# A change to a kernel

A Trainium2 kernel in Tile for eight cores. Each change is traced through the code before it is run; then its result is given, and at the end why.

## The inputs

From the reference program:

~~~python
kernel_name = 'mk_seq_preln_d1_jaxref_r8_d7b363'
_drawn_inputs = setup_float32
def setup_float32(seed: int=0):
    np.random.seed(seed)
    _w = jnp.asarray
    def _L0_attn_setup():
        import jax, jax.numpy as jnp
        import numpy as np
        NUM_HEADS = 16
        DIM = 128
        key = jax.random.key(0)
        kx, kwq, kbq, kwk, kbk = jax.random.split(key, 5)
        B, N, C = (2, 256, DIM)
        s = 1.0 / np.sqrt(C)
        return {'x': jax.random.normal(kx, (B, N, C), dtype=jnp.float32), 'Wq': jax.random.normal(kwq, (C, C), dtype=jnp.float32) * s, 'bq': jax.random.normal(kbq, (C,), dtype=jnp.float32) * 0.01, 'Wk': jax.random.normal(kwk, (C, C), dtype=jnp.float32) * s, 'bk': jax.random.normal(kbk, (C,), dtype=jnp.float32) * 0.01}
    _L0_attn_in = _L0_attn_setup()
    def _L0_ffn_setup():
        import jax, jax.numpy as jnp
        import numpy as np
        D_MODEL = 128
        N_EXPERTS = 8
        TOP_K = 2
        FFN_HIDDEN = 4 * D_MODEL
        key = jax.random.key(0)
        ks = jax.random.split(key, 6)
        def xavier(k, shape):
            fan_in, fan_out = (shape[-2], shape[-1])
            lim = jnp.sqrt(6.0 / (fan_in + fan_out))
            return jax.random.uniform(k, shape, jnp.float32, -lim, lim)
        x = jax.random.normal(ks[0], (4, 256, D_MODEL), jnp.float32)
        w_gate = xavier(ks[1], (N_EXPERTS, D_MODEL))
        W1 = xavier(ks[2], (N_EXPERTS, D_MODEL, FFN_HIDDEN))
        b1 = jnp.zeros((N_EXPERTS, FFN_HIDDEN), jnp.float32)
        W2 = xavier(ks[3], (N_EXPERTS, FFN_HIDDEN, D_MODEL))
        b2 = jnp.zeros((N_EXPERTS, D_MODEL), jnp.float32)
        return {'x': x, 'w_gate': w_gate, 'W1': W1, 'b1': b1, 'W2': W2, 'b2': b2}
    _L0_ffn_in = _L0_ffn_setup()
    _d = {'L0_attn_x': _L0_attn_in['x'], 'L0_attn_Wq': _L0_attn_in['Wq'], 'L0_attn_bq': _L0_attn_in['bq'], 'L0_attn_Wk': _L0_attn_in['Wk'], 'L0_attn_bk': _L0_attn_in['bk'], 'L0_ffn_w_gate': _L0_ffn_in['w_gate'], 'L0_ffn_W1': _L0_ffn_in['W1'], 'L0_ffn_b1': _L0_ffn_in['b1'], 'L0_ffn_W2': _L0_ffn_in['W2'], 'L0_ffn_b2': _L0_ffn_in['b2']}
    _x0 = _d['L0_attn_x']
    _d['L0_attn_x'] = jax.random.normal(jax.random.fold_in(jax.random.key(0), 1), (4, 512, 128), dtype=_x0.dtype)
    del _x0
    return _d
def setup_float32(seed=0):
    import zlib
    import numpy as np
    out = dict(_drawn_inputs(seed))
    spreads = {'L0_ffn_b1': (0.0, 0.1), 'L0_ffn_b2': (0.0, 0.1)}
    factors = {'L0_attn_bq': 37.686, 'L0_attn_bk': 3.684}
    for name, (base, spread) in spreads.items():
        noise = np.random.default_rng([zlib.crc32(name.encode()), seed]).standard_normal(out[name].shape)
        drawn = base * np.exp(spread * noise) if base else spread * noise
        out[name] = jnp.asarray(drawn.astype(out[name].dtype))
    for name, factor in factors.items():
        out[name] = (out[name] * factor).astype(out[name].dtype)
    return out
def setup_inputs():
    return {k: jnp.asarray(v).astype(jnp.bfloat16) for k, v in setup_float32(0).items()}
~~~

## The kernel

This version passes the check below.

~~~python
import numpy as np
import ml_dtypes
from concourse import mybir, bass
AF = mybir.ActivationFunctionType
ALU = mybir.AluOpType
AX = mybir.AxisListType
BF = mybir.dt.bfloat16
F32 = mybir.dt.float32
I32 = mybir.dt.int32
SCALE = 128.0 ** -0.5
EPS = 1e-5
def input_shard_spec():
    return {"L0_attn_x": (("core_a", "core_b"), None, None)}
def kernel(tc, ins, outs):
    nc = tc.nc
    out = outs[0]
    with (
        tc.sbuf_pool(name="cst", bufs=1) as cst,
        tc.sbuf_pool(name="wk", bufs=2) as wk,
        tc.psum_pool(name="ps_s", bufs=2) as ps_s,
        tc.psum_pool(name="ps_a", bufs=2) as ps_a,
        tc.psum_pool(name="ps_m", bufs=2) as ps_m,
    ):
        x_sb = cst.tile([128, 2, 2, 128], BF, name="x_sb")
        nc.sync.dma_start(out=x_sb[:], in_=ins["L0_attn_x"][0].rearrange("(h p t) d -> p h t d", h=2, t=2))
        half = nc.vector.partition_id() % 2
        c128 = np.zeros((128, 132), np.float32)
        c128[:, :128] = np.eye(128)
        for j in range(4):
            c128[:, 128 + j] = ((np.arange(128) % 32) // 8 == j)
        c_dr = nc.inline_tensor(c128.astype(ml_dtypes.bfloat16), name="c_ident")
        cb = cst.tile([128, 132], BF, name="cb")
        nc.scalar.dma_start(out=cb[:], in_=c_dr[:, :])
        ident = cb[:, 0:128]
        wkq = cst.tile([128, 2, 128], BF, name="wkq")
        nc.sync.dma_start(out=wkq[:, 0, :], in_=ins["L0_attn_Wk"][:, :])
        nc.scalar.dma_start(out=wkq[:, 1, :], in_=ins["L0_attn_Wq"][:, :])
        brow = cst.tile([1, 2, 128], BF, name="brow")
        nc.gpsimd.dma_start(out=brow[:, 0, :], in_=ins["L0_attn_bk"][:].unsqueeze(0))
        nc.gpsimd.dma_start(out=brow[:, 1, :], in_=ins["L0_attn_bq"][:].unsqueeze(0))
        wg = cst.tile([8, 128], BF, name="wg")
        nc.gpsimd.dma_start(out=wg[:], in_=ins["L0_ffn_w_gate"][:, :])
        w1 = cst.tile([128, 8, 512], BF, name="w1")
        nc.sync.dma_start(out=w1[:], in_=ins["L0_ffn_W1"].rearrange("e d h -> d e h"))
        w2 = cst.tile([128, 8, 4, 128], BF, name="w2")
        nc.sync.dma_start(out=w2[:], in_=ins["L0_ffn_W2"].rearrange("e (p c) d -> p e c d", c=4))
        b1t = cst.tile([128, 2, 512], BF, name="b1t")
        nc.gpsimd.dma_start(out=b1t[0:128:32, :, :], in_=ins["L0_ffn_b1"].rearrange("(s g) h -> g s h", g=4))
        b2r = cst.tile([1, 1024], BF, name="b2r")
        nc.gpsimd.dma_start(out=b2r[:], in_=ins["L0_ffn_b2"][:, :].flatten().unsqueeze(0))
        nc.scalar.preload_act_table_set("natural_log_exp_and_others")
        ones = cst.tile([128, 128], BF, name="ones")
        nc.vector.memset(ones[:], 1.0)
        epst = cst.tile([128, 1], F32, name="epst")
        nc.vector.memset(epst[:], EPS)
        tri = cst.tile([128, 8, 8], F32, name="tri")
        nc.gpsimd.memset(tri[:], 0.0)
        for e in range(1, 8):
            nc.gpsimd.memset(tri[:, e, 0:e], 1.0)
        en = cst.tile([128, 8], F32, name="en")
        nc.gpsimd.memset(en[:], float(np.exp(1.0)))
        mhalf = cst.tile([128, 1], F32, name="mhalf")
        nc.gpsimd.memset(mhalf[:], -0.5)
        mskf = cst.tile([128, 4], F32, name="mskf")
        nc.vector.tensor_copy(mskf[:], cb[:, 128:132])
        kT = cst.tile([128, 4, 128], BF, name="kT")
        vaug = cst.tile([128, 4, 16, 10], BF, name="vaug")
        nc.gpsimd.memset(vaug[:, :, :, 8:10], 1.0)
        qm = cst.tile([128, 2, 4, 128], BF, name="qm")
        xown = cst.tile([128, 2, 128], BF, name="xown")
        wgT = cst.tile([128, 8], BF, name="wgT")
        pt = ps_m.tile([128, 8], BF, name="m")
        nc.tensor.transpose(pt[:], wg[:], ident[0:8, 0:8])
        nc.vector.tensor_copy(wgT[:], pt[:])
        def ln1_tile(i):
            hsel = half if i < 2 else 1 - half
            t = i % 2
            xs = x_sb[:, bass.ds(hsel, 1), t, :].squeeze(1)
            st = wk.tile([128, 6], F32, name="st")
            mv = wk.tile([128, 2], F32, name="mv")
            nc.vector.bn_stats(st[:], xs)
            nc.vector.bn_aggr(mv[:], st[:])
            lg = wk.tile([128, 1], F32, name="lg")
            nc.scalar.activation(lg[:], mv[:, 1:2], AF.Ln, bias=epst[:])
            rs = wk.tile([128, 1], F32, name="rs")
            nc.scalar.activation(rs[:], lg[:], AF.Exp, scale=-0.5)
            xn = wk.tile([128, 128], BF, name="xn")
            nc.vector.tensor_scalar(xn[:], xs, mv[:, 0:1], rs[:], op0=ALU.subtract, op1=ALU.mult)
            p = ps_m.tile([128, 128], BF, name="m")
            nc.tensor.transpose(p[:], xn[:], ident)
            xnT = wk.tile([128, 128], BF, name="xnT")
            nc.vector.tensor_copy(xnT[:], p[:])
            pq = ps_m.tile([128, 3, 128], F32, name="m")
            nc.tensor.matmul(pq[:, 0, :], lhsT=brow[:, 0, :], rhs=ones[0:1, :], start=True, stop=False, skip_group_check=True)
            nc.tensor.matmul(pq[:, 0, :], lhsT=wkq[:, 0, :], rhs=xnT[:], start=False, stop=True, skip_group_check=True)
            if i < 2:
                nc.tensor.matmul(pq[:, 1, :], lhsT=brow[:, 1, :], rhs=ones[0:1, :], start=False, stop=False, skip_group_check=True)
                nc.tensor.matmul(pq[:, 1, :], lhsT=wkq[:, 1, :], rhs=xnT[:], start=False, stop=True, skip_group_check=True)
            nc.tensor.matmul(pq[:, 2, :], lhsT=ones[0:1, :], rhs=brow[:, 0, :], start=False, stop=False, skip_group_check=True)
            nc.tensor.matmul(pq[:, 2, :], lhsT=xnT[:], rhs=wkq[:, 0, :], start=False, stop=True, skip_group_check=True)
            nc.vector.tensor_copy(kT[:, i, :], pq[:, 0, :])
            if i < 2:
                for j in range(4):
                    nc.vector.tensor_scalar(qm[:, t, j, :], pq[:, 1, :], mskf[:, j:j + 1], None, op0=ALU.mult)
            nc.vector.tensor_copy(vaug[:, i, :, 0:8], pq[:, 2, :].rearrange("p (h d) -> p h d", d=8))
            if i < 2:
                nc.vector.tensor_copy(xown[:, t, :], xs)
        for i in range(4):
            ln1_tile(i)
        def attention(t):
            av = ps_a.tile([128, 16, 10], F32, name="acc")
            first = True
            for kc in range(4):
                for gp in range(2):
                    s = ps_s.tile([128, 2, 4, 128], F32, name="s")
                    for g2 in range(2):
                        g = 2 * gp + g2
                        nc.tensor.matmul(
                            s[:, g2, :, :], lhsT=kT[32 * g:32 * g + 32, kc, :], rhs=qm[32 * g:32 * g + 32, t, :, :],
                            start=True, stop=True, skip_group_check=True)
                    p = wk.tile([128, 8, 128], BF, name="p")
                    nc.scalar.activation(p[:], s[:].rearrange("p a b c -> p (a b) c"), AF.Exp, scale=SCALE)
                    for hh in range(8):
                        h = gp * 8 + hh
                        nc.tensor.matmul(av[:, h, 0:9], lhsT=p[:, hh, :], rhs=vaug[:, kc, h, 0:9],
                                         start=first, stop=(kc == 3), skip_group_check=True)
                        first = False
            return av
        def post_attention(t, av):
            rc = wk.tile([128, 16], F32, name="rc")
            nc.vector.reciprocal(rc[:], av[:, :, 8])
            x2 = wk.tile([128, 128], F32, name="x2")
            nc.vector.tensor_tensor(out=x2[:].rearrange("p (h d) -> p h d", d=8), in0=av[:, :, 0:8],
                                    in1=rc[:].unsqueeze(2).to_broadcast([128, 16, 8]), op=ALU.mult)
            nc.vector.tensor_tensor(out=x2[:], in0=x2[:], in1=xown[:, t, :], op=ALU.add)
            st = wk.tile([128, 6], F32, name="st2")
            mv = wk.tile([128, 2], F32, name="mv2")
            nc.vector.bn_stats(st[:], x2[:])
            nc.vector.bn_aggr(mv[:], st[:])
            ve = wk.tile([128, 1], F32, name="ve2")
            nc.vector.tensor_scalar(ve[:], mv[:, 1:2], EPS, None, op0=ALU.add)
            rs = wk.tile([128, 1], F32, name="rs2")
            nc.gpsimd.tensor_tensor(out=rs[:], in0=ve[:], in1=mhalf[:], op=ALU.pow)
            xn = wk.tile([128, 128], BF, name="xn2")
            nc.vector.tensor_scalar(xn[:], x2[:], mv[:, 0:1], rs[:], op0=ALU.subtract, op1=ALU.mult)
            p = ps_m.tile([128, 128], BF, name="m")
            nc.tensor.transpose(p[:], xn[:], ident)
            xnT = wk.tile([128, 128], BF, name="xn2T")
            nc.vector.tensor_copy(xnT[:], p[:])
            lgp = ps_m.tile([128, 8], F32, name="m")
            nc.tensor.matmul(lgp[:], lhsT=xnT[:], rhs=wgT[:], start=True, stop=True, skip_group_check=True)
            lg = wk.tile([128, 8], F32, name="lg2")
            nc.vector.tensor_copy(lg[:], lgp[:])
            mx = wk.tile([128, 1], F32, name="mx")
            nc.vector.reduce_max(mx[:], lg[:], axis=AX.X)
            ls = wk.tile([128, 8], F32, name="ls")
            nc.vector.tensor_scalar(ls[:], lg[:], mx[:], None, op0=ALU.subtract)
            ex = wk.tile([128, 8], F32, name="ex")
            nc.gpsimd.tensor_tensor(out=ex[:], in0=en[:], in1=ls[:], op=ALU.pow)
            sm = wk.tile([128, 1], F32, name="sm")
            nc.vector.reduce_sum(sm[:], ex[:], axis=AX.X)
            rsm = wk.tile([128, 1], F32, name="rsm")
            nc.vector.reciprocal(rsm[:], sm[:])
            lj = lg[:].unsqueeze(1).to_broadcast([128, 8, 8])
            le = lg[:].unsqueeze(2).to_broadcast([128, 8, 8])
            gt = wk.tile([128, 8, 8], F32, name="gt")
            nc.vector.tensor_tensor(out=gt[:], in0=lj, in1=le, op=ALU.is_gt)
            eq = wk.tile([128, 8, 8], F32, name="eq")
            nc.vector.tensor_tensor(out=eq[:], in0=lj, in1=le, op=ALU.is_equal)
            nc.vector.tensor_tensor(out=eq[:], in0=eq[:], in1=tri[:], op=ALU.mult)
            nc.vector.tensor_tensor(out=gt[:], in0=gt[:], in1=eq[:], op=ALU.add)
            rk = wk.tile([128, 8], F32, name="rk")
            nc.vector.reduce_sum(rk[:], gt[:], axis=AX.X)
            cw = wk.tile([128, 8], F32, name="cw")
            nc.vector.tensor_scalar(cw[:], rk[:], 1.5, rsm[:], op0=ALU.is_lt, op1=ALU.mult)
            nc.vector.tensor_tensor(out=cw[:], in0=cw[:], in1=ex[:], op=ALU.mult)
            return x2, xnT, cw
        mine = cst.tile([128, 2, 128], BF, name="mine")
        every = cst.tile([128, 8, 2, 128], BF, name="every")
        def ffn(t, x2, xnT, cw):
            acc = x2
            for eh in range(2):
                y = ps_a.tile([128, 4, 128], F32, name="acc")
                nc.tensor.matmul(y[:].rearrange("p e d -> p (e d)"), lhsT=ones[0:1, :], rhs=b2r[0:1, eh * 512:eh * 512 + 512],
                                 start=True, stop=False, skip_group_check=True)
                for ep in range(2):
                    hps = ps_s.tile([128, 2, 4, 128], F32, name="s")
                    for e2 in range(2):
                        e = eh * 4 + ep * 2 + e2
                        g, sl = e % 4, e // 4
                        for c in range(4):
                            nc.tensor.matmul(hps[:, e2, c, :], lhsT=b1t[32 * g:32 * g + 1, sl, c::4], rhs=ones[32 * g:32 * g + 1, :],
                                             start=(c == 0), stop=False, skip_group_check=True)
                    for e2 in range(2):
                        e = eh * 4 + ep * 2 + e2
                        for c in range(4):
                            nc.tensor.matmul(hps[:, e2, c, :], lhsT=w1[:, e, c::4], rhs=xnT[:],
                                             start=False, stop=True, skip_group_check=True)
                    ge = wk.tile([128, 8, 128], BF, name="ge")
                    nc.scalar.activation(ge[:], hps[:].rearrange("p a b c -> p (a b) c"), AF.Gelu)
                    for e2 in range(2):
                        e = eh * 4 + ep * 2 + e2
                        for c in range(4):
                            nc.tensor.matmul(y[:, ep * 2 + e2, :], lhsT=ge[:, e2 * 4 + c, :], rhs=w2[:, e, c, :],
                                             start=False, stop=(c == 3), skip_group_check=True)
                for e4 in range(4):
                    e = eh * 4 + e4
                    last = e == 7
                    nacc = mine[:, t, :] if last else wk.tile([128, 128], F32, name="accs")[:]
                    nc.vector.scalar_tensor_tensor(out=nacc, in0=y[:, e4, :], scalar=cw[:, e:e + 1], in1=acc[:] if acc is x2 else acc,
                                                   op0=ALU.mult, op1=ALU.add)
                    acc = nacc
        avA = attention(0)
        rA = post_attention(0, avA)
        avB = attention(1)
        nc.scalar.preload_act_table(AF.Gelu)
        rB = post_attention(1, avB)
        ffn(0, *rA)
        ffn(1, *rB)
        with tc.collective(replica_groups=[list(range(8))], shared_outs=[every[:]], sems=1) as cc:
            (recv,) = cc.sems
            cc.remote_dma_broadcast_einops(every[:].rearrange("p r t d -> p r (t d)"), mine[:].rearrange("p t d -> p (t d)"),
                                           remote_sem=recv, repeat="R p f -> S p R f")
            cc.wait_inc(recv, 16, acquire=[every[:]])
        nc.sync.dma_start(out=out.rearrange("b (h p t) d -> p (b h) t d", h=2, t=2), in_=every[:])
~~~

## The check

Each version is built for the chip and then run in the instruction-level simulator with its race detector on. The run must end, and the outputs must be finite and agree with the reference within bounds. A version can fail by a data race, a semaphore race, a deadlock, NaN or inf, wrong values, a read of memory that it has not written, or a refusal by the build. The simulator fills memory that was never written with NaN and refuses most reads of bytes that still belong to an earlier tile. Tile gives a tile its slot at its first write; tiles of one tag take their slots in the order in which the code first writes them, while other ready work may be reordered; a deadlock over slots is found when the kernel is built.

## Change 1, to the kernel above

~~~diff
--- before.py
+++ after.py
@@ -4,9 +4,9 @@
 AF = mybir.ActivationFunctionType
 ALU = mybir.AluOpType
 AX = mybir.AxisListType
+ET = mybir.EngineType
 BF = mybir.dt.bfloat16
 F32 = mybir.dt.float32
-I32 = mybir.dt.int32
 SCALE = 128.0 ** -0.5
 EPS = 1e-5
 def input_shard_spec():
@@ -21,205 +21,327 @@
         tc.psum_pool(name="ps_a", bufs=2) as ps_a,
         tc.psum_pool(name="ps_m", bufs=2) as ps_m,
     ):
-        x_sb = cst.tile([128, 2, 2, 128], BF, name="x_sb")
-        nc.sync.dma_start(out=x_sb[:], in_=ins["L0_attn_x"][0].rearrange("(h p t) d -> p h t d", h=2, t=2))
-        half = nc.vector.partition_id() % 2
-        c128 = np.zeros((128, 132), np.float32)
-        c128[:, :128] = np.eye(128)
-        for j in range(4):
-            c128[:, 128 + j] = ((np.arange(128) % 32) // 8 == j)
-        c_dr = nc.inline_tensor(c128.astype(ml_dtypes.bfloat16), name="c_ident")
-        cb = cst.tile([128, 132], BF, name="cb")
-        nc.scalar.dma_start(out=cb[:], in_=c_dr[:, :])
-        ident = cb[:, 0:128]
-        wkq = cst.tile([128, 2, 128], BF, name="wkq")
-        nc.sync.dma_start(out=wkq[:, 0, :], in_=ins["L0_attn_Wk"][:, :])
-        nc.scalar.dma_start(out=wkq[:, 1, :], in_=ins["L0_attn_Wq"][:, :])
-        brow = cst.tile([1, 2, 128], BF, name="brow")
-        nc.gpsimd.dma_start(out=brow[:, 0, :], in_=ins["L0_attn_bk"][:].unsqueeze(0))
-        nc.gpsimd.dma_start(out=brow[:, 1, :], in_=ins["L0_attn_bq"][:].unsqueeze(0))
-        wg = cst.tile([8, 128], BF, name="wg")
-        nc.gpsimd.dma_start(out=wg[:], in_=ins["L0_ffn_w_gate"][:, :])
-        w1 = cst.tile([128, 8, 512], BF, name="w1")
-        nc.sync.dma_start(out=w1[:], in_=ins["L0_ffn_W1"].rearrange("e d h -> d e h"))
-        w2 = cst.tile([128, 8, 4, 128], BF, name="w2")
-        nc.sync.dma_start(out=w2[:], in_=ins["L0_ffn_W2"].rearrange("e (p c) d -> p e c d", c=4))
-        b1t = cst.tile([128, 2, 512], BF, name="b1t")
-        nc.gpsimd.dma_start(out=b1t[0:128:32, :, :], in_=ins["L0_ffn_b1"].rearrange("(s g) h -> g s h", g=4))
-        b2r = cst.tile([1, 1024], BF, name="b2r")
-        nc.gpsimd.dma_start(out=b2r[:], in_=ins["L0_ffn_b2"][:, :].flatten().unsqueeze(0))
-        nc.scalar.preload_act_table_set("natural_log_exp_and_others")
-        ones = cst.tile([128, 128], BF, name="ones")
-        nc.vector.memset(ones[:], 1.0)
-        epst = cst.tile([128, 1], F32, name="epst")
-        nc.vector.memset(epst[:], EPS)
-        tri = cst.tile([128, 8, 8], F32, name="tri")
-        nc.gpsimd.memset(tri[:], 0.0)
-        for e in range(1, 8):
-            nc.gpsimd.memset(tri[:, e, 0:e], 1.0)
-        en = cst.tile([128, 8], F32, name="en")
-        nc.gpsimd.memset(en[:], float(np.exp(1.0)))
-        mhalf = cst.tile([128, 1], F32, name="mhalf")
-        nc.gpsimd.memset(mhalf[:], -0.5)
-        mskf = cst.tile([128, 4], F32, name="mskf")
-        nc.vector.tensor_copy(mskf[:], cb[:, 128:132])
-        kT = cst.tile([128, 4, 128], BF, name="kT")
-        vaug = cst.tile([128, 4, 16, 10], BF, name="vaug")
-        nc.gpsimd.memset(vaug[:, :, :, 8:10], 1.0)
-        qm = cst.tile([128, 2, 4, 128], BF, name="qm")
-        xown = cst.tile([128, 2, 128], BF, name="xown")
-        wgT = cst.tile([128, 8], BF, name="wgT")
-        pt = ps_m.tile([128, 8], BF, name="m")
-        nc.tensor.transpose(pt[:], wg[:], ident[0:8, 0:8])
-        nc.vector.tensor_copy(wgT[:], pt[:])
-        def ln1_tile(i):
-            hsel = half if i < 2 else 1 - half
-            t = i % 2
-            xs = x_sb[:, bass.ds(hsel, 1), t, :].squeeze(1)
-            st = wk.tile([128, 6], F32, name="st")
-            mv = wk.tile([128, 2], F32, name="mv")
-            nc.vector.bn_stats(st[:], xs)
-            nc.vector.bn_aggr(mv[:], st[:])
-            lg = wk.tile([128, 1], F32, name="lg")
-            nc.scalar.activation(lg[:], mv[:, 1:2], AF.Ln, bias=epst[:])
-            rs = wk.tile([128, 1], F32, name="rs")
-            nc.scalar.activation(rs[:], lg[:], AF.Exp, scale=-0.5)
-            xn = wk.tile([128, 128], BF, name="xn")
-            nc.vector.tensor_scalar(xn[:], xs, mv[:, 0:1], rs[:], op0=ALU.subtract, op1=ALU.mult)
-            p = ps_m.tile([128, 128], BF, name="m")
-            nc.tensor.transpose(p[:], xn[:], ident)
-            xnT = wk.tile([128, 128], BF, name="xnT")
-            nc.vector.tensor_copy(xnT[:], p[:])
-            pq = ps_m.tile([128, 3, 128], F32, name="m")
-            nc.tensor.matmul(pq[:, 0, :], lhsT=brow[:, 0, :], rhs=ones[0:1, :], start=True, stop=False, skip_group_check=True)
-            nc.tensor.matmul(pq[:, 0, :], lhsT=wkq[:, 0, :], rhs=xnT[:], start=False, stop=True, skip_group_check=True)
-            if i < 2:
-                nc.tensor.matmul(pq[:, 1, :], lhsT=brow[:, 1, :], rhs=ones[0:1, :], start=False, stop=False, skip_group_check=True)
-                nc.tensor.matmul(pq[:, 1, :], lhsT=wkq[:, 1, :], rhs=xnT[:], start=False, stop=True, skip_group_check=True)
-            nc.tensor.matmul(pq[:, 2, :], lhsT=ones[0:1, :], rhs=brow[:, 0, :], start=False, stop=False, skip_group_check=True)
-            nc.tensor.matmul(pq[:, 2, :], lhsT=xnT[:], rhs=wkq[:, 0, :], start=False, stop=True, skip_group_check=True)
-            nc.vector.tensor_copy(kT[:, i, :], pq[:, 0, :])
-            if i < 2:
+        everyA = cst.tile([128, 8, 128], BF, name="everyA")
+        everyB = cst.tile([128, 8, 128], BF, name="everyB")
+        mineA = cst.tile([128, 128], BF, name="mineA")
+        mineB = cst.tile([128, 128], BF, name="mineB")
+        with tc.manual_schedule(engines={ET.PE, ET.Activation, ET.DVE, ET.Pool, ET.SP}):
+            half = nc.vector.snap(nc.vector.partition_id() % 2)
+            halfp = nc.gpsimd.snap(nc.gpsimd.partition_id() % 2)
+            x_sb = cst.tile([128, 2, 2, 128], BF, name="x_sb")
+            nc.sync.dma_start(out=x_sb[:], in_=ins["L0_attn_x"][0].rearrange("(h p t) d -> p h t d", h=2, t=2))
+            nc.scalar.preload_act_table_set("natural_log_exp_and_others")
+            wkq = cst.tile([128, 2, 128], BF, name="wkq")
+            nc.scalar.dma_start(out=wkq[:, 1, :], in_=ins["L0_attn_Wq"][:, :])
+            c_dr = nc.inline_tensor(np.eye(128, dtype=np.float32).astype(ml_dtypes.bfloat16), name="c_ident")
+            ident = cst.tile([128, 128], BF, name="ident")
+            nc.sync.dma_start(out=ident[:], in_=c_dr[:, :])
+            nc.sync.dma_start(out=wkq[:, 0, :], in_=ins["L0_attn_Wk"][:, :])
+            m4 = np.zeros((4, 128), np.float32)
+            for j in range(4):
+                m4[j] = ((np.arange(128) % 32) // 8 == j)
+            m4_dr = nc.inline_tensor(m4.astype(ml_dtypes.bfloat16), name="c_m4")
+            bq4 = cst.tile([4, 2, 128], BF, name="bq4")
+            nc.scalar.dma_start(out=bq4[:, 0, :], in_=ins["L0_attn_bq"][:].unsqueeze(0).to_broadcast([4, 128]))
+            nc.sync.dma_start(out=bq4[:, 1, :], in_=m4_dr[:, :])
+            bkr = cst.tile([1, 128], BF, name="bkr")
+            nc.sync.dma_start(out=bkr[:], in_=ins["L0_attn_bk"][:].unsqueeze(0))
+            wg = cst.tile([8, 128], BF, name="wg")
+            nc.sync.dma_start(out=wg[:], in_=ins["L0_ffn_w_gate"][:, :])
+            b2t = cst.tile([8, 128], BF, name="b2t")
+            nc.sync.dma_start(out=b2t[:], in_=ins["L0_ffn_b2"][:, :])
+            b1r = cst.tile([64, 128], BF, name="b1r")
+            for r in range(2):
+                nc.sync.dma_start(out=b1r[32 * r:32 * r + 32, :], in_=ins["L0_ffn_b1"].rearrange("e (c p) -> (e c) p", c=4))
+            w1 = cst.tile([128, 8, 512], BF, name="w1")
+            nc.sync.dma_start(out=w1[:], in_=ins["L0_ffn_W1"].rearrange("e d h -> d e h"))
+            w2 = cst.tile([128, 8, 4, 128], BF, name="w2")
+            nc.sync.dma_start(out=w2[:], in_=ins["L0_ffn_W2"].rearrange("e (c p) d -> p e c d", c=4))
+            ones = cst.tile([1, 512], BF, name="ones")
+            nc.vector.memset(ones[:], 1.0)
+            epst = cst.tile([128, 1], F32, name="epst")
+            nc.vector.memset(epst[:], EPS)
+            kT = cst.tile([128, 4, 128], BF, name="kT")
+            vaug = cst.tile([128, 4, 16, 10], BF, name="vaug")
+            qm = cst.tile([128, 2, 4, 128], BF, name="qm")
+            xown = cst.tile([128, 2, 128], BF, name="xown")
+            wqm = cst.tile([128, 4, 4, 32], BF, name="wqm")
+            nc.gpsimd.memset(wqm[:], 0.0)
+            for j in range(4):
+                nc.gpsimd.tensor_copy(wqm[:, j, :, 8 * j:8 * j + 8],
+                                      wkq[:, 1, :].rearrange("p (g c) -> p g c", g=4)[:, :, 8 * j:8 * j + 8])
+            bqm = cst.tile([4, 128], BF, name="bqm")
+            nc.gpsimd.tensor_tensor(out=bqm[:], in0=bq4[:, 0, :], in1=bq4[:, 1, :], op=ALU.mult)
+            nc.gpsimd.memset(vaug[:, :, :, 8:10], 1.0)
+            def xs_v(i):
+                return x_sb[:, bass.ds(half if i < 2 else 1 - half, 1), i % 2, :].squeeze(1)
+            def xs_g(i):
+                return x_sb[:, bass.ds(halfp if i < 2 else 1 - halfp, 1), i % 2, :].squeeze(1)
+            st = cst.tile([128, 4, 6], F32, name="st")
+            mv = cst.tile([128, 4, 2], F32, name="mv")
+            lg = cst.tile([128, 4], F32, name="lg")
+            rs = cst.tile([128, 4], F32, name="rs")
+            xn = cst.tile([128, 4, 128], BF, name="xn")
+            xnT = cst.tile([128, 4, 128], BF, name="xnT")
+            nc.vector.bn_stats(st[:, 0, :], xs_v(0))
+            nc.vector.bn_stats(st[:, 1, :], xs_v(1))
+            nc.vector.bn_aggr(mv[:, 0, :], st[:, 0, :])
+            nc.scalar.activation(lg[:, 0:1], mv[:, 0, 1:2], AF.Ln, bias=epst[:])
+            nc.scalar.activation(rs[:, 0:1], lg[:, 0:1], AF.Exp, scale=-0.5)
+            nc.vector.bn_stats(st[:, 2, :], xs_v(2))
+            nc.vector.bn_stats(st[:, 3, :], xs_v(3))
+            for i in range(1, 4):
+                nc.vector.bn_aggr(mv[:, i, :], st[:, i, :])
+            nc.scalar.activation(lg[:, 1:4], mv[:, 1:4, 1], AF.Ln, bias=epst[:])
+            nc.scalar.activation(rs[:, 1:4], lg[:, 1:4], AF.Exp, scale=-0.5)
+            nc.vector.tensor_scalar(xn[:, 0, :], xs_v(0), mv[:, 0, 0:1], rs[:, 0:1], op0=ALU.subtract, op1=ALU.mult)
+            for i in range(1, 4):
+                eng = nc.vector if i == 1 else nc.gpsimd
+                eng.tensor_scalar(xn[:, i, :], (xs_v if i == 1 else xs_g)(i), mv[:, i, 0:1], rs[:, i:i + 1], op0=ALU.subtract, op1=ALU.mult)
+            nc.gpsimd.tensor_copy(xown[:, 0, :], xs_g(0))
+            nc.gpsimd.tensor_copy(xown[:, 1, :], xs_g(1))
+            def q_bias(pq):
+                nc.tensor.matmul(pq[:].rearrange("p j n -> p (j n)"), lhsT=bqm[:], rhs=ident[0:4, 0:4].unsqueeze(2).to_broadcast([4, 4, 128]),
+                                 start=True, stop=False, skip_group_check=True)
+            def q_proj(pq, t):
                 for j in range(4):
-                    nc.vector.tensor_scalar(qm[:, t, j, :], pq[:, 1, :], mskf[:, j:j + 1], None, op0=ALU.mult)
-            nc.vector.tensor_copy(vaug[:, i, :, 0:8], pq[:, 2, :].rearrange("p (h d) -> p h d", d=8))
-            if i < 2:
-                nc.vector.tensor_copy(xown[:, t, :], xs)
-        for i in range(4):
-            ln1_tile(i)
-        def attention(t):
-            av = ps_a.tile([128, 16, 10], F32, name="acc")
-            first = True
-            for kc in range(4):
-                for gp in range(2):
-                    s = ps_s.tile([128, 2, 4, 128], F32, name="s")
-                    for g2 in range(2):
-                        g = 2 * gp + g2
-                        nc.tensor.matmul(
-                            s[:, g2, :, :], lhsT=kT[32 * g:32 * g + 32, kc, :], rhs=qm[32 * g:32 * g + 32, t, :, :],
-                            start=True, stop=True, skip_group_check=True)
-                    p = wk.tile([128, 8, 128], BF, name="p")
-                    nc.scalar.activation(p[:], s[:].rearrange("p a b c -> p (a b) c"), AF.Exp, scale=SCALE)
-                    for hh in range(8):
-                        h = gp * 8 + hh
-                        nc.tensor.matmul(av[:, h, 0:9], lhsT=p[:, hh, :], rhs=vaug[:, kc, h, 0:9],
-                                         start=first, stop=(kc == 3), skip_group_check=True)
-                        first = False
-            return av
-        def post_attention(t, av):
-            rc = wk.tile([128, 16], F32, name="rc")
-            nc.vector.reciprocal(rc[:], av[:, :, 8])
-            x2 = wk.tile([128, 128], F32, name="x2")
-            nc.vector.tensor_tensor(out=x2[:].rearrange("p (h d) -> p h d", d=8), in0=av[:, :, 0:8],
-                                    in1=rc[:].unsqueeze(2).to_broadcast([128, 16, 8]), op=ALU.mult)
-            nc.vector.tensor_tensor(out=x2[:], in0=x2[:], in1=xown[:, t, :], op=ALU.add)
-            st = wk.tile([128, 6], F32, name="st2")
-            mv = wk.tile([128, 2], F32, name="mv2")
-            nc.vector.bn_stats(st[:], x2[:])
-            nc.vector.bn_aggr(mv[:], st[:])
-            ve = wk.tile([128, 1], F32, name="ve2")
-            nc.vector.tensor_scalar(ve[:], mv[:, 1:2], EPS, None, op0=ALU.add)
-            rs = wk.tile([128, 1], F32, name="rs2")
-            nc.gpsimd.tensor_tensor(out=rs[:], in0=ve[:], in1=mhalf[:], op=ALU.pow)
-            xn = wk.tile([128, 128], BF, name="xn2")
-            nc.vector.tensor_scalar(xn[:], x2[:], mv[:, 0:1], rs[:], op0=ALU.subtract, op1=ALU.mult)
-            p = ps_m.tile([128, 128], BF, name="m")
-            nc.tensor.transpose(p[:], xn[:], ident)
-            xnT = wk.tile([128, 128], BF, name="xn2T")
-            nc.vector.tensor_copy(xnT[:], p[:])
-            lgp = ps_m.tile([128, 8], F32, name="m")
-            nc.tensor.matmul(lgp[:], lhsT=xnT[:], rhs=wgT[:], start=True, stop=True, skip_group_check=True)
-            lg = wk.tile([128, 8], F32, name="lg2")
-            nc.vector.tensor_copy(lg[:], lgp[:])
-            mx = wk.tile([128, 1], F32, name="mx")
-            nc.vector.reduce_max(mx[:], lg[:], axis=AX.X)
-            ls = wk.tile([128, 8], F32, name="ls")
-            nc.vector.tensor_scalar(ls[:], lg[:], mx[:], None, op0=ALU.subtract)
-            ex = wk.tile([128, 8], F32, name="ex")
-            nc.gpsimd.tensor_tensor(out=ex[:], in0=en[:], in1=ls[:], op=ALU.pow)
-            sm = wk.tile([128, 1], F32, name="sm")
-            nc.vector.reduce_sum(sm[:], ex[:], axis=AX.X)
-            rsm = wk.tile([128, 1], F32, name="rsm")
-            nc.vector.reciprocal(rsm[:], sm[:])
-            lj = lg[:].unsqueeze(1).to_broadcast([128, 8, 8])
-            le = lg[:].unsqueeze(2).to_broadcast([128, 8, 8])
-            gt = wk.tile([128, 8, 8], F32, name="gt")
-            nc.vector.tensor_tensor(out=gt[:], in0=lj, in1=le, op=ALU.is_gt)
-            eq = wk.tile([128, 8, 8], F32, name="eq")
-            nc.vector.tensor_tensor(out=eq[:], in0=lj, in1=le, op=ALU.is_equal)
-            nc.vector.tensor_tensor(out=eq[:], in0=eq[:], in1=tri[:], op=ALU.mult)
-            nc.vector.tensor_tensor(out=gt[:], in0=gt[:], in1=eq[:], op=ALU.add)
-            rk = wk.tile([128, 8], F32, name="rk")
-            nc.vector.reduce_sum(rk[:], gt[:], axis=AX.X)
-            cw = wk.tile([128, 8], F32, name="cw")
-            nc.vector.tensor_scalar(cw[:], rk[:], 1.5, rsm[:], op0=ALU.is_lt, op1=ALU.mult)
-            nc.vector.tensor_tensor(out=cw[:], in0=cw[:], in1=ex[:], op=ALU.mult)
-            return x2, xnT, cw
-        mine = cst.tile([128, 2, 128], BF, name="mine")
-        every = cst.tile([128, 8, 2, 128], BF, name="every")
-        def ffn(t, x2, xnT, cw):
-            acc = x2
-            for eh in range(2):
-                y = ps_a.tile([128, 4, 128], F32, name="acc")
-                nc.tensor.matmul(y[:].rearrange("p e d -> p (e d)"), lhsT=ones[0:1, :], rhs=b2r[0:1, eh * 512:eh * 512 + 512],
+                    nc.tensor.matmul(pq[:, j, :], lhsT=wqm[:, j, :, :].rearrange("p g c -> p (g c)"), rhs=xnT[:, t, :],
+                                     start=False, stop=True, skip_group_check=True)
+            pt0 = ps_m.tile([128, 128], BF, name="m")
+            nc.tensor.transpose(pt0[:], xn[:, 0, :], ident[:])
+            nc.vector.tensor_copy(xnT[:, 0, :], pt0[:])
+            pq = ps_a.tile([128, 4, 128], F32, name="acc")
+            q_bias(pq)
+            pk = ps_m.tile([128, 2, 128], F32, name="m")
+            nc.tensor.matmul(pk[:, 0, :], lhsT=bkr[:], rhs=ones[0:1, 0:128], start=True, stop=False, skip_group_check=True)
+            nc.tensor.matmul(pk[:, 1, :], lhsT=ones[0:1, 0:128], rhs=bkr[:], start=False, stop=False, skip_group_check=True)
+            nc.tensor.matmul(pk[:, 0, :], lhsT=wkq[:, 0, :], rhs=xnT[:, 0, :], start=False, stop=True, skip_group_check=True)
+            q_proj(pq, 0)
+            nc.tensor.matmul(pk[:, 1, :], lhsT=xnT[:, 0, :], rhs=wkq[:, 0, :], start=False, stop=True, skip_group_check=True)
+            nc.vector.tensor_copy(kT[:, 0, :], pk[:, 0, :])
+            nc.vector.tensor_copy(qm[:, 0, 0:2, :], pq[:, 0:2, :])
+            nc.scalar.activation(qm[:, 0, 2:4, :], pq[:, 2:4, :], AF.Copy)
+            nc.vector.tensor_copy(vaug[:, 0, :, 0:8], pk[:, 1, :].rearrange("p (h d) -> p h d", d=8))
+            def rest_T():
+                pt = ps_m.tile([128, 3, 128], BF, name="m")
+                for i in range(1, 4):
+                    nc.tensor.transpose(pt[:, i - 1, :], xn[:, i, :], ident[:])
+                nc.vector.tensor_copy(xnT[:, 1:4, :], pt[:])
+            def rest_K():
+                p = ps_m.tile([128, 3, 128], F32, name="m")
+                pf = p[:].rearrange("p a b -> p (a b)")
+                nc.tensor.matmul(pf, lhsT=bkr[:], rhs=ones[0:1, 0:384], start=True, stop=False, skip_group_check=True)
+                nc.tensor.matmul(pf, lhsT=wkq[:, 0, :], rhs=xnT[:, 1:4, :].rearrange("p a b -> p (a b)"), start=False, stop=True, skip_group_check=True)
+                nc.vector.tensor_copy(kT[:, 1:4, :], p[:])
+            def rest_V():
+                p = ps_m.tile([128, 3, 128], F32, name="m")
+                nc.tensor.matmul(p[:], lhsT=ones[0:1, 0:128], rhs=bkr[:].unsqueeze(1).to_broadcast([1, 3, 128]),
                                  start=True, stop=False, skip_group_check=True)
-                for ep in range(2):
-                    hps = ps_s.tile([128, 2, 4, 128], F32, name="s")
-                    for e2 in range(2):
-                        e = eh * 4 + ep * 2 + e2
-                        g, sl = e % 4, e // 4
-                        for c in range(4):
-                            nc.tensor.matmul(hps[:, e2, c, :], lhsT=b1t[32 * g:32 * g + 1, sl, c::4], rhs=ones[32 * g:32 * g + 1, :],
-                                             start=(c == 0), stop=False, skip_group_check=True)
-                    for e2 in range(2):
-                        e = eh * 4 + ep * 2 + e2
-                        for c in range(4):
-                            nc.tensor.matmul(hps[:, e2, c, :], lhsT=w1[:, e, c::4], rhs=xnT[:],
-                                             start=False, stop=True, skip_group_check=True)
-                    ge = wk.tile([128, 8, 128], BF, name="ge")
-                    nc.scalar.activation(ge[:], hps[:].rearrange("p a b c -> p (a b) c"), AF.Gelu)
-                    for e2 in range(2):
-                        e = eh * 4 + ep * 2 + e2
-                        for c in range(4):
-                            nc.tensor.matmul(y[:, ep * 2 + e2, :], lhsT=ge[:, e2 * 4 + c, :], rhs=w2[:, e, c, :],
-                                             start=False, stop=(c == 3), skip_group_check=True)
-                for e4 in range(4):
-                    e = eh * 4 + e4
-                    last = e == 7
-                    nacc = mine[:, t, :] if last else wk.tile([128, 128], F32, name="accs")[:]
-                    nc.vector.scalar_tensor_tensor(out=nacc, in0=y[:, e4, :], scalar=cw[:, e:e + 1], in1=acc[:] if acc is x2 else acc,
-                                                   op0=ALU.mult, op1=ALU.add)
-                    acc = nacc
-        avA = attention(0)
-        rA = post_attention(0, avA)
-        avB = attention(1)
-        nc.scalar.preload_act_table(AF.Gelu)
-        rB = post_attention(1, avB)
-        ffn(0, *rA)
-        ffn(1, *rB)
-        with tc.collective(replica_groups=[list(range(8))], shared_outs=[every[:]], sems=1) as cc:
-            (recv,) = cc.sems
-            cc.remote_dma_broadcast_einops(every[:].rearrange("p r t d -> p r (t d)"), mine[:].rearrange("p t d -> p (t d)"),
-                                           remote_sem=recv, repeat="R p f -> S p R f")
-            cc.wait_inc(recv, 16, acquire=[every[:]])
-        nc.sync.dma_start(out=out.rearrange("b (h p t) d -> p (b h) t d", h=2, t=2), in_=every[:])
+                for i in range(1, 4):
+                    nc.tensor.matmul(p[:, i - 1, :], lhsT=xnT[:, i, :], rhs=wkq[:, 0, :], start=False, stop=True, skip_group_check=True)
+                for i in range(1, 4):
+                    nc.vector.tensor_copy(vaug[:, i, :, 0:8], p[:, i - 1, :].rearrange("p (h d) -> p h d", d=8))
+            def q_B():
+                p = ps_m.tile([128, 4, 128], F32, name="m")
+                q_bias(p)
+                q_proj(p, 1)
+                nc.vector.tensor_copy(qm[:, 1, :, :], p[:])
+            tri = cst.tile([128, 8, 8], F32, name="tri")
+            en = cst.tile([128, 8], F32, name="en")
+            wgT = cst.tile([128, 8], BF, name="wgT")
+            def late_const():
+                nc.gpsimd.memset(tri[:], 0.0)
+                for e in range(1, 8):
+                    nc.gpsimd.memset(tri[:, e, 0:e], 1.0)
+                nc.gpsimd.memset(en[:], float(np.exp(1.0)))
+                pt = ps_m.tile([128, 8], BF, name="m")
+                nc.tensor.transpose(pt[:], wg[:], ident[0:8, 0:8])
+                nc.vector.tensor_copy(wgT[:], pt[:])
+            batches = [(t, kc, gp) for t in range(2) for kc in range(4) for gp in range(2)]
+            stiles, ptiles, av = {}, {}, {}
+            def emit_S(i):
+                t, kc, gp = batches[i]
+                s = ps_s.tile([128, 2, 4, 128], F32, name="s")
+                for g2 in range(2):
+                    g = 2 * gp + g2
+                    nc.tensor.matmul(s[:, g2, :, :], lhsT=kT[32 * g:32 * g + 32, kc, :], rhs=qm[32 * g:32 * g + 32, t, :, :],
+                                     start=True, stop=True, skip_group_check=True)
+                stiles[i] = s
+            def emit_exp(i):
+                s = stiles[i]
+                p = wk.tile([128, 8, 128], BF, name="p")
+                nc.scalar.activation(p[:], s[:].rearrange("p a b c -> p (a b) c"), AF.Exp, scale=SCALE)
+                ptiles[i] = p
+            def emit_AV(i):
+                t, kc, gp = batches[i]
+                if kc == 0 and gp == 0:
+                    av[t] = ps_a.tile([128, 16, 10], F32, name="acc")
+                a, p = av[t], ptiles[i]
+                for hh in range(8):
+                    h = gp * 8 + hh
+                    nc.tensor.matmul(a[:, h, 0:9], lhsT=p[:, hh, :], rhs=vaug[:, kc, h, 0:9],
+                                     start=(kc == 0 and h == 0), stop=(kc == 3), skip_group_check=True)
+            R = {}
+            def post1(t):
+                rc = wk.tile([128, 16], F32, name="rc")
+                nc.vector.reciprocal(rc[:], av[t][:, :, 8])
+                x2 = wk.tile([128, 128], F32, name="x2")
+                nc.vector.tensor_tensor(out=x2[:].rearrange("p (h d) -> p h d", d=8), in0=av[t][:, :, 0:8],
+                                        in1=rc[:].unsqueeze(2).to_broadcast([128, 16, 8]), op=ALU.mult)
+                nc.vector.tensor_tensor(out=x2[:], in0=x2[:], in1=xown[:, t, :], op=ALU.add)
+                st2 = wk.tile([128, 6], F32, name="st2")
+                mv2 = wk.tile([128, 2], F32, name="mv2")
+                nc.vector.bn_stats(st2[:], x2[:])
+                nc.vector.bn_aggr(mv2[:], st2[:])
+                rs2 = wk.tile([128, 1], F32, name="rs2")
+                nc.gpsimd.tensor_scalar(rs2[:], mv2[:, 1:2], EPS, -0.5, op0=ALU.add, op1=ALU.pow)
+                xn2 = wk.tile([128, 128], BF, name="xn2")
+                nc.vector.tensor_scalar(xn2[:], x2[:], mv2[:, 0:1], rs2[:], op0=ALU.subtract, op1=ALU.mult)
+                R[t] = [x2, xn2]
+            def post2(t):
+                x2, xn2 = R[t]
+                p = ps_m.tile([128, 128], BF, name="m")
+                nc.tensor.transpose(p[:], xn2[:], ident[:])
+                x2T = wk.tile([128, 128], BF, name="xn2T")
+                nc.vector.tensor_copy(x2T[:], p[:])
+                R[t].append(x2T)
+            def gate(t):
+                x2, xn2, x2T = R[t]
+                lgp = ps_m.tile([128, 8], F32, name="m")
+                nc.tensor.matmul(lgp[:], lhsT=x2T[:], rhs=wgT[:], start=True, stop=True, skip_group_check=True)
+                lg2 = wk.tile([128, 8], F32, name="lg2")
+                nc.vector.tensor_copy(lg2[:], lgp[:])
+                mx = wk.tile([128, 1], F32, name="mx")
+                nc.vector.reduce_max(mx[:], lg2[:], axis=AX.X)
+                ls = wk.tile([128, 8], F32, name="ls")
+                nc.vector.tensor_scalar(ls[:], lg2[:], mx[:], None, op0=ALU.subtract)
+                ex = wk.tile([128, 8], F32, name="ex")
+                nc.gpsimd.tensor_tensor(out=ex[:], in0=en[:], in1=ls[:], op=ALU.pow)
+                lj = lg2[:].unsqueeze(1).to_broadcast([128, 8, 8])
+                le = lg2[:].unsqueeze(2).to_broadcast([128, 8, 8])
+                gt = wk.tile([128, 8, 8], F32, name="gt")
+                nc.vector.tensor_tensor(out=gt[:], in0=lj, in1=le, op=ALU.is_gt)
+                eq = wk.tile([128, 8, 8], F32, name="eq")
+                nc.vector.tensor_tensor(out=eq[:], in0=lj, in1=le, op=ALU.is_equal)
+                nc.vector.tensor_tensor(out=eq[:], in0=eq[:], in1=tri[:], op=ALU.mult)
+                nc.vector.tensor_tensor(out=gt[:], in0=gt[:], in1=eq[:], op=ALU.add)
+                rk = wk.tile([128, 8], F32, name="rk")
+                nc.vector.reduce_sum(rk[:], gt[:], axis=AX.X)
+                sm = wk.tile([128, 1], F32, name="sm")
+                nc.vector.reduce_sum(sm[:], ex[:], axis=AX.X)
+                rsm = wk.tile([128, 1], F32, name="rsm")
+                nc.vector.reciprocal(rsm[:], sm[:])
+                cw = wk.tile([128, 8], F32, name="cw")
+                nc.vector.tensor_scalar(cw[:], rk[:], 1.5, rsm[:], op0=ALU.is_lt, op1=ALU.mult)
+                nc.vector.tensor_tensor(out=cw[:], in0=cw[:], in1=ex[:], op=ALU.mult)
+                cwb = wk.tile([128, 8], BF, name="cwb")
+                nc.vector.tensor_copy(cwb[:], cw[:])
+                pc = ps_m.tile([8, 128], BF, name="m")
+                nc.tensor.transpose(pc[:], cwb[:], ident[:])
+                cwT = wk.tile([8, 128], BF, name="cwT")
+                nc.vector.tensor_copy(cwT[:], pc[:])
+                pb = ps_m.tile([128, 128], F32, name="m")
+                nc.tensor.matmul(pb[:], lhsT=cwT[:], rhs=b2t[:], start=True, stop=True, skip_group_check=True)
+                acc0 = wk.tile([128, 128], F32, name="acc0")
+                nc.vector.tensor_tensor(out=acc0[:], in0=x2[:], in1=pb[:], op=ALU.add)
+                R[t] += [cw, acc0]
+            def w1_bias(h, e, r):
+                nc.tensor.matmul(h, lhsT=b1r[32 * r:32 * r + 32, :],
+                                 rhs=ident[32 * r:32 * r + 32, 32 * r + 4 * e:32 * r + 4 * e + 4].unsqueeze(2).to_broadcast([32, 4, 128]),
+                                 start=True, stop=False, skip_group_check=True)
+            def w1_main(h, e, x2T):
+                for c in range(4):
+                    nc.tensor.matmul(h[:, c, :], lhsT=w1[:, e, 128 * c:128 * c + 128], rhs=x2T[:],
+                                     start=False, stop=True, skip_group_check=True)
+            hA = cst.tile([128, 8, 4, 128], BF, name="hA")
+            def preA(e):
+                h = ps_m.tile([128, 4, 128], F32, name="m")
+                w1_bias(h[:], e, 0)
+                w1_main(h, e, R[0][2])
+                nc.vector.tensor_copy(hA[:, e, :, :], h[:])
+            extras = {
+                0: [rest_T, rest_K, rest_V],
+                1: [late_const],
+                2: [q_B],
+                8: [lambda: post1(0)],
+                9: [lambda: post2(0)],
+                10: [lambda: preA(0)],
+                11: [lambda: preA(1), lambda: preA(2)],
+                12: [lambda: preA(3), lambda: gate(0)],
+                13: [lambda: preA(4), lambda: preA(5)],
+                14: [lambda: preA(6), lambda: preA(7)],
+            }
+            emit_S(0)
+            emit_S(1)
+            rest_T()
+            rest_K()
+            rest_V()
+            extras[0] = []
+            emit_exp(0)
+            for i in range(16):
+                if i + 1 < 16:
+                    emit_exp(i + 1)
+                if i + 2 < 16:
+                    emit_S(i + 2)
+                emit_AV(i)
+                for f in extras.get(i, []):
+                    f()
+            nc.scalar.preload_act_table(AF.Gelu)
+            yA = {}
+            def w2_main(y, e4, e, ge):
+                for c in range(4):
+                    nc.tensor.matmul(y[:, e4, :], lhsT=ge[:, c, :], rhs=w2[:, e, c, :],
+                                     start=(e4 == 0 and c == 0), stop=(c == 3), skip_group_check=True)
+            def combine(t, y, e4, e, acc, mine):
+                nacc = mine[:] if e == 7 else wk.tile([128, 128], F32, name="accs")[:]
+                nc.vector.scalar_tensor_tensor(out=nacc, in0=y[:, e4, :], scalar=R[t][3][:, e:e + 1], in1=acc,
+                                               op0=ALU.mult, op1=ALU.add)
+                return nacc
+            geA = []
+            for q in range(4):
+                ge = wk.tile([128, 2, 4, 128], BF, name="ge")
+                nc.scalar.activation(ge[:], hA[:, 2 * q:2 * q + 2, :, :], AF.Gelu)
+                geA.append(ge)
+                if q == 0:
+                    post1(1)
+                if q % 2 == 0:
+                    y = ps_a.tile([128, 4, 128], F32, name="acc")
+                    yA[q // 2] = y
+                for e2 in range(2):
+                    w2_main(yA[q // 2], 2 * (q % 2) + e2, 2 * q + e2, ge[:, e2])
+                if q == 1:
+                    post2(1)
+            hB = {}
+            def w1B(q):
+                h = ps_s.tile([128, 2, 4, 128], F32, name="s")
+                for e2 in range(2):
+                    w1_bias(h[:, e2], 2 * q + e2, e2)
+                for e2 in range(2):
+                    w1_main(h[:, e2], 2 * q + e2, R[1][2])
+                hB[q] = h
+            accA = R[0][4][:]
+            for e in range(8):
+                accA = combine(0, yA[e // 4], e % 4, e, accA, mineA)
+            w1B(0)
+            w1B(1)
+            gate(1)
+            accB = R[1][4][:]
+            geB, yB = {}, {}
+            for q in range(4):
+                ge = wk.tile([128, 2, 4, 128], BF, name="ge")
+                nc.scalar.activation(ge[:], hB[q][:], AF.Gelu)
+                if q + 2 < 4:
+                    w1B(q + 2)
+                if q % 2 == 0:
+                    yB[q // 2] = ps_a.tile([128, 4, 128], F32, name="acc")
+                for e2 in range(2):
+                    w2_main(yB[q // 2], 2 * (q % 2) + e2, 2 * q + e2, ge[:, e2])
+                for e2 in range(2):
+                    accB = combine(1, yB[q // 2], 2 * (q % 2) + e2, 2 * q + e2, accB, mineB)
+        ov = out.rearrange("b (h p t) d -> p (b h) t d", h=2, t=2)
+        for t, (mn, ev) in enumerate(((mineA, everyA), (mineB, everyB))):
+            with tc.collective(replica_groups=[list(range(8))], shared_outs=[ev[:]], sems=1) as cc:
+                (recv,) = cc.sems
+                cc.remote_dma_broadcast_einops(ev[:], mn[:], remote_sem=recv, repeat="R p f -> S p R f")
+                cc.wait_inc(recv, 16, acquire=[ev[:]])
+            nc.sync.dma_start(out=ov[:, :, t, :], in_=ev[:])
~~~

### Trace

1. Hunks, in order.
- Header: adds `ET`, drops the unused `I32`.
- Loads: `ident`, `bq4`, `bkr`, `b2t`, `b1r` replace `cb`, `brow`, `b2r`, `b1t`; `w2` is now split `(c p)`; the loads sit inside `tc.manual_schedule`.
- Projection: the mask moves into `wqm`/`bqm`. Tile 0 uses `pq` (tag "acc") and `pk` (tag "m"). Tiles 1 to 3 go through `rest_T`, `rest_K`, `rest_V` and `q_B`.
- Attention: 16 batches, pipelined over tags "s", "p" and "acc".
- FFN: half 0 hidden values go to `hA`; half 1 uses `hB` in tag "s". `b2` enters through `cwT`.
- End: two collectives, on `mineA`/`everyA` and `mineB`/`everyB`.

2. Masked q. `wqm` is zeroed on GpSimd, then `wqm[:, j, :, 8 * j:8 * j + 8]` takes the same columns of Wq. For j=2, columns 16 to 23 of every 32-group are filled. This equals the old mask `(arange % 32)//8 == j`. `bqm[j, m] = bq[m] * m4[j, m]`, and the rhs `ident[0:4, 0:4]` broadcast to [4,4,128] selects row j, so `pq[m, j, n]` starts as the masked bias. `start=True` covers all 512 columns, and the four `q_proj` matmuls then add. The memset and copy both write `wqm`, and Tile orders the copy after the memset. The output in `q_bias` is flattened to [128,512] while the rhs has shape [4,4,128]. Element counts agree; whether the builder compares shapes is not printed.

3. `pk` flags. `pk[:, 0, :]` has `start=True`; `pk[:, 1, :]` has `start=False`. Does the second add to stale data? The Trainium skill's PSUM page says the first flag clears the bits of the whole 2 KiB bank on the quadrants written, so the second overwrites. No later start in that bank clears the first group. `rest_K` starts with 384 columns and `rest_V` with [128,3,128]; their later matmuls add inside those columns.

4. `pq` is read by two engines: `nc.vector.tensor_copy(qm[:, 0, 0:2, :], pq[:, 0:2, :])` and `nc.scalar.activation(qm[:, 0, 2:4, :], pq[:, 2:4, :], AF.Copy)`. One [128,4,128] fp32 tile is exactly one bank, and the skill's PSUM page counts read against read as a collision. Does anything order them? Both accesses are to the same tile, and Tile serializes any same-bank pair of two engines within a tensor. A manual schedule names an instruction order; nothing printed removes generated waits. DVE then ACT is acyclic. This stays open only insofar as manual mode is not shown.

5. First reads. S(0) and S(1) are kc=0 and need only `kT[:, 0]` and `qm[:, 0]`, written just before. S(2) is kc=1 and is emitted at i=0, after the early `rest_K()`. AV(2) needs `vaug[:, 1]`, from `rest_V`. S(8), the first with t=1, comes at i=6, and `q_B` ran at i=2. `vaug` columns 8:10 are memset and 0:8 copied, while matmuls read 0:9. `extras[0]` is emptied, so nothing repeats. `wgT`, `tri` and `en` come from i=1, before `gate(0)` at i=12.

6. Slots of "s" and "p", in fixed program order. S(0) and S(1) fill both "s" slots. At i=0: exp(1), S(2) (waits for exp(0)), AV(0). At i=1: exp(2) takes p(0)'s slot after AV(0), then S(3) after exp(1). At i=7: exp(8), S(9), AV(7). At i=15 only AV(15). Each slot's last reader precedes its next first writer in the emitted order, so there is no cycle.

7. Slots of "acc". The order is `pq`, `av[0]`, `av[1]`, `yA[0]`, `yA[1]`, `yB[0]`, `yB[1]`. `av[1]` at i=8 reuses `pq`, read long before. `yA[0]` follows `post1(1)` in q=0 and takes `av[0]`, last read by `post1(0)` at i=8. `yA[1]` at q=2 takes `av[1]`, read in `post1(1)`. Both `yB` tiles come after all eight A combines. Could `yA[1]` meet a late reader? `post1(1)` stands two trips earlier, so not.

8. Slots of "m" (two, one bank each). `pt0`, `pk`, `rest_T`, `rest_K`, `rest_V`: each tile has its copy emitted before the tile two places later. `gate` uses `lgp`, `pc`, `pb` with each copy between; `preA` copies at once. `hB[2]` is emitted after gelu of `hB[0]`, and `hB[3]` after gelu of `hB[1]`. The "accs" chain reads only its predecessor, so two slots suffice. PSUM totals 4+2+2 = 8 banks.

9. First FFN matmul. `b1r` row 4e+c holds `b1[e, 128c+p]`. `ident[32r.., 32r+4e : 32r+4e+4]` selects it; e=7 gives columns 28 to 31, inside the block. `w1[:, e, 128c:128c+128]` and w2's `(c p)` use the same split, so hidden index 128c+p matches throughout. For `hB`, the biases use row groups 0 and 32 but different banks (e2), so the row-tile collision does not arise. The K=128 matmuls that follow add with `start=False`.

10. Second matmul and combine. `start=(e4 == 0 and c == 0)` clears each bank of y once; e4=1 to 3 find clear bits and overwrite on c=0. `R[t]` grows to [x2, xn2, x2T, cw, acc0], so indices 2, 3 and 4 fit their uses, and `gate` unpacks three before extending. acc0 = x2 + sum of cw·b2, the bias the old `y` carried. Rounding cw and the hidden values to bf16 gives about 2^-9 relative error, no change of magnitude.

11. Operand rules. `post1` and `combine` each take one PSUM tensor input. GpSimd touches only SBUF, including `tensor_scalar` with add then pow on `mv2`: (var+EPS)^-0.5, as before. The skill does not say whether that form takes pow on GpSimd; the old code used pow there through `tensor_tensor`. `xs_g` uses a GpSimd value and `xs_v` a Vector value, both snapped. SBUF growth (`hA` 8 KiB) is small.

12. Queue cycles. ACT's Copy waits for PE, which waits for DVE's `xnT`, which waits for the early Ln/Exp. `post2(1)` on PE waits for `post1(1)` on DVE, which needs AV(15) and a GpSimd pow, all earlier. `gate(1)` follows `w1B(1)`, whose "s" slots were freed by exp(14) and exp(15). All edges point backwards.

13. Collectives. Each has its own `shared_outs`, its own `sems=1`, and a wait of 16 acquiring its own buffer. `mineA` and `mineB` are each written fully at e=7. Could B's arrivals satisfy A's wait? They are requested as separate semaphores; how the builder numbers and clears them is not printed. Output slices t=0 and t=1 are disjoint, rank R mapping to (b,h) as before.

14. Weighing. No printed line gives a certain fault. The riskiest new access is the pair of reads of `pq` by DVE and ACT in one bank, closed by Tile's same-bank serialization within one tensor. Remaining doubts, in order, are manual mode, the two collectives' semaphores, and builder checks on the [4,4,128] rhs. A pass is forecast.

Verdict before the run: it passes the check (chance of passing: 73 in 100).

### Result

The version was refused by the build.

~~~text
AssertionError: tensor_scalar on nc.gpsimd: op0=add and op1=pow must each be one of bypass, add, subtract, mult, max, min, is_equal, is_gt, is_ge, is_le, is_lt, the Pool engine's TENSOR_SCALAR op set (neuron-cc: NCC_IXCG966 "Instruction engine check failed (Pool)"; a bit-vector op pair is a Vector-engine-only form there, NCC_IBIR766). not_equal and the bit-vector ops run on nc.vector.tensor_scalar; divide, pow, mod and abs_max on neither engine's tensor_scalar
~~~

## Trying a fix

The message refuses a `tensor_scalar` on `nc.gpsimd` with op0=add and op1=pow: each op must be in a list that has add but not pow, and pow is on neither engine's `tensor_scalar`. The only such line is in `post1`, `nc.gpsimd.tensor_scalar(rs2[:], mv2[:, 1:2], EPS, -0.5, op0=ALU.add, op1=ALU.pow)`. Change 1 fused two old instructions into it: a Vector add of EPS into `ve`, then a GpSimd `tensor_tensor` pow against `mhalf`. Step 11 of the trace named the doubt but passed it. A repair has to supply (var + EPS)^-0.5 without pow in a `tensor_scalar`; moving the line to `nc.vector` would be refused too. The old pair serves, with `mhalf` set beside `en`. The other GpSimd `tensor_scalar`, for `xn`, uses subtract and mult, both listed; `gate` already takes pow through `tensor_tensor`.

~~~diff
--- before.py
+++ after.py
@@ -149,4 +149,5 @@
             tri = cst.tile([128, 8, 8], F32, name="tri")
             en = cst.tile([128, 8], F32, name="en")
+            mhalf = cst.tile([128, 1], F32, name="mhalf")
             wgT = cst.tile([128, 8], BF, name="wgT")
             def late_const():
@@ -155,4 +156,5 @@
                     nc.gpsimd.memset(tri[:, e, 0:e], 1.0)
                 nc.gpsimd.memset(en[:], float(np.exp(1.0)))
+                nc.gpsimd.memset(mhalf[:], -0.5)
                 pt = ps_m.tile([128, 8], BF, name="m")
                 nc.tensor.transpose(pt[:], wg[:], ident[0:8, 0:8])
@@ -195,5 +197,7 @@
                 nc.vector.bn_aggr(mv2[:], st2[:])
                 rs2 = wk.tile([128, 1], F32, name="rs2")
-                nc.gpsimd.tensor_scalar(rs2[:], mv2[:, 1:2], EPS, -0.5, op0=ALU.add, op1=ALU.pow)
+                ve2 = wk.tile([128, 1], F32, name="ve2")
+                nc.vector.tensor_scalar(ve2[:], mv2[:, 1:2], EPS, None, op0=ALU.add)
+                nc.gpsimd.tensor_tensor(out=rs2[:], in0=ve2[:], in1=mhalf[:], op=ALU.pow)
                 xn2 = wk.tile([128, 128], BF, name="xn2")
                 nc.vector.tensor_scalar(xn2[:], x2[:], mv2[:, 0:1], rs2[:], op0=ALU.subtract, op1=ALU.mult)
~~~

The pow goes back to the form that the passing version built. `late_const` runs at i=1 and `post1(0)` at i=8, so `mhalf` is written first. The Vector add precedes the Pool pow, which precedes `xn2`, so no queue cycle arises; "ve2" adds two small slots. The refusal came while `post1(0)` was being traced, so later builder checks, the manual schedule and the two collectives are still untested. They carry most of the remaining risk. Chance of passing: 75 in 100.

The patched version passed the check.

The run confirms the repair as a whole, on the simulator and not on a chip. No run tested a hunk alone. The patch cures the fault for the check: pow now runs in an accepted instruction. It gives up the fused GpSimd instruction, so `rs2` again waits for a separate Vector add. That add could also have stayed on GpSimd as a `tensor_scalar`, since add is in the listed set.

## Why change 1 failed

What decides is the op set of the instruction form on its engine, which the build's message gives; it is tested when the line is traced, so data and schedule play no part. Before the change, these lines were protected because the Vector `tensor_scalar` held only the addition of `EPS`, and the power was left to a GpSimd `tensor_tensor`.

On a chip. The build refuses this version, so no program exists and nothing reaches a chip.

The trace in hindsight. Step 11 went wrong. It reached the exact instruction, "`tensor_scalar` with add then pow on `mv2`", raised the doubt whether that form takes pow on GpSimd, and then leaned on "the old code used pow there through `tensor_tensor`". That is a different instruction, and its acceptance shows nothing about the op set of `tensor_scalar`. The doubt was then dropped: step 14's list of remaining doubts does not name it, and its "builder checks on the [4,4,128] rhs" is the separate doubt of step 2.

The printed kernel held a warning: it spent a separate Vector add, a constant tile `mhalf` and a `tensor_tensor` on this one expression, and likewise raised `en` to `ls` through `tensor_tensor`. Both uses of pow there avoid `tensor_scalar`. That does not prove the rule, but the fused form is the one new pairing of op and instruction on GpSimd that the printed kernel uses on no engine. It deserved first rank, above the `pq` reads that step 4 had largely closed. The doubts that step 14 did list, manual mode, the two collectives and the rhs shape, did not stop the patched version.

To carry over. When a change puts an ALU op into another instruction form or on another engine, check each op against the op set of that form on that engine; an op accepted in one form, as pow was in the GpSimd `tensor_tensor`, is no evidence for another.
